# A change to a kernel

A Trainium2 kernel in raw Bass. Each change is traced through the code before it is run; then its result is given, and at the end why.

## The inputs

From the reference program:

~~~python
kernel_name = 'mk_sandwich_d1_jaxref_r8_bdc7f3'
_drawn_inputs = setup_inputs
def setup_inputs(seed: int=0):
    np.random.seed(seed)
    _w = jnp.asarray
    def _L0_attn_setup():
        import jax, jax.numpy as jnp
        import numpy as np
        B, T, C = (64, 32, 128)
        N_HEAD, HEAD_SIZE, KV_RANK = (16, 64, 128)
        BLOCK_SIZE = 32
        key = jax.random.key(seed)
        ks = jax.random.split(key, 5)
        HD = N_HEAD * HEAD_SIZE
        def init(k, shape):
            fan_in = shape[0]
            bound = 1.0 / np.sqrt(fan_in)
            return jax.random.uniform(k, shape, jnp.float32, -bound, bound)
        return {'x': jax.random.normal(ks[0], (B, T, C), jnp.float32), 'w_kv_down': init(ks[1], (C, KV_RANK)), 'w_kv_up': init(ks[2], (KV_RANK, 2 * HD)), 'w_q': init(ks[3], (C, HD)), 'w_out': init(ks[4], (HD, C))}
    _L0_attn_in = _L0_attn_setup()
    def _L0_ffn_setup():
        import jax, jax.numpy as jnp
        import numpy as np
        B, S, D, F, E = (1, 128, 128, 512, 8)
        EPS = 1e-05
        def _sublayer(xs, g, b, W1e, b1e, W2e, b2e):
            mu = jnp.mean(xs, axis=-1, keepdims=True)
            var = jnp.mean(jnp.square(xs - mu), axis=-1, keepdims=True)
            h = (xs - mu) * jax.lax.rsqrt(var + EPS) * g + b
            return xs + jax.nn.relu(h @ W1e.T + b1e) @ W2e.T + b2e
        key = jax.random.key(seed)
        ks = jax.random.split(key, 4)
        x = jax.random.normal(ks[0], (B, S, D), jnp.float32)
        centroids = jax.random.normal(ks[1], (E, D), jnp.float32) * 0.1
        gamma = jnp.ones((E, D), jnp.float32)
        beta = jnp.zeros((E, D), jnp.float32)
        W1 = jax.random.normal(ks[2], (E, F, D), jnp.float32) * 0.02
        b1 = jnp.zeros((E, F), jnp.float32)
        W2 = jax.random.normal(ks[3], (E, D, F), jnp.float32) * 0.02
        b2 = jnp.zeros((E, D), jnp.float32)
        return {'x': x, 'centroids': centroids, 'gamma': gamma, 'beta': beta, 'W1': W1, 'b1': b1, 'W2': W2, 'b2': b2}
    _L0_ffn_in = _L0_ffn_setup()
    _d = {'L0_attn_x': _L0_attn_in['x'], 'L0_attn_w_kv_down': _L0_attn_in['w_kv_down'], 'L0_attn_w_kv_up': _L0_attn_in['w_kv_up'], 'L0_attn_w_q': _L0_attn_in['w_q'], 'L0_attn_w_out': _L0_attn_in['w_out'], 'L0_ffn_centroids': _L0_ffn_in['centroids'], 'L0_ffn_gamma': _L0_ffn_in['gamma'], 'L0_ffn_beta': _L0_ffn_in['beta'], 'L0_ffn_W1': _L0_ffn_in['W1'], 'L0_ffn_b1': _L0_ffn_in['b1'], 'L0_ffn_W2': _L0_ffn_in['W2'], 'L0_ffn_b2': _L0_ffn_in['b2']}
    _x0 = _d['L0_attn_x']
    _d['L0_attn_x'] = jax.random.normal(jax.random.fold_in(jax.random.key(seed), 1), (32, 256, 128), dtype=_x0.dtype)
    del _x0
    return _d
def setup_inputs(seed=0):
    import zlib
    import numpy as np
    out = dict(_drawn_inputs(seed))
    spreads = {'L0_ffn_gamma': (1.0, 0.6),
     'L0_ffn_beta': (0.0, 2.0),
     'L0_ffn_b1': (0.0, 0.755),
     'L0_ffn_b2': (0.0, 0.1)}
    factors = {}
    for name, (base, spread) in spreads.items():
        noise = np.random.default_rng([zlib.crc32(name.encode()), seed]).standard_normal(out[name].shape)
        drawn = base * np.exp(spread * noise) if base else spread * noise
        out[name] = jnp.asarray(drawn.astype(out[name].dtype))
    for name, factor in factors.items():
        out[name] = (out[name] * factor).astype(out[name].dtype)
    return out
~~~

## The kernel

This version passes the check below. Parts that the changes do not touch are left out, as marked.

~~~python
from contextlib import ExitStack
import concourse.bass as bass
from concourse import mybir
ALU = mybir.AluOpType
ACT = mybir.ActivationFunctionType
AX = mybir.AxisListType
F32 = mybir.dt.float32
F32R = mybir.dt.float32r
BF16 = mybir.dt.bfloat16
U32 = mybir.dt.uint32
I32 = mybir.dt.int32
P = 128
EPS = 1e-5
MASKED = -3.0e38
C_RSTD = 128
C_SHIFT = 129
C_RSTD2 = 130
C_SCORE = 131
C_ID = 132
ROW = 136
NOWHERE = 1 << 20
QCOLS = ((0, P), (P, 3 * P))
def block_kernel(nc, x, wd_t, wup, wq_t, wo, cent_t, gamma_t, beta_t, ffn_w, out):
    ntok, C = x.shape
    T = 256
    NB = ntok // T
    HD = wup.shape[1] // 2
    D = 64
    NH = HD // D
    E = cent_t.shape[1]
    FB = ffn_w.shape[2] // (2 * P)
    PAIRS = NH // 2
    SLOTS = 2 * PAIRS
    ITERS = NB // 2
    PAD = 2 * T
    REGION = ntok + T
    TILES = ntok // T + E - 1
    TILES += -TILES % 8
    assert C == P and PAIRS == 8 and NB % 2 == 0 and ITERS >= 2
    rows = nc.dram_tensor("routed_rows", [E * REGION + T, ROW], F32, kind="Internal").ap()
    with ExitStack() as ctx:
        def sb(name, shape, dt=F32):
            return ctx.enter_context(nc.sbuf_tensor(name, shape, dt))
        def ps(name, shape, dt=F32):
            return ctx.enter_context(nc.psum_tensor(name, shape, dt))
        def sem(name):
            return ctx.enter_context(nc.semaphore(name))
        psT = ps("psT", [P, 2, T])
        psS = ps("psS", [P, 2, 512])
        psP = ps("psP", [P, 2, 512])
        psZU = ps("psZU", [P, 2, 512])
        psZ = psZU[:, 0, :].rearrange("p (h q) -> p h q", h=2)
        psU = psZU[:, 1, :]
        psM = ps("psM", [P, 512])
        psB = (psP[:, :, 0:P], psZU[:, :, 0:P])
        psPh = psP[:, :, 0:384].rearrange("p e (n c) -> p e n c", c=64)
        def by_half(buf, b):
            return buf[:, b].rearrange("p h (k e c) -> p e (h k) c", k=3, e=2)
        qk_hi = sb("qk_hi", [P, PAIRS, 2, P], F32R)
        qk_lo = sb("qk_lo", [P, PAIRS, 2, P], F32R)
        b_hi = sb("b_hi", [P, NH, P], F32R)
        b_lo = sb("b_lo", [P, NH, P], F32R)
        cent = sb("cent", [P, E])
        gam = sb("gam", [P, E])
        bet = sb("bet", [P, E])
        wx = sb("wx", [P, E, 2 * FB * P + FB + 1])
        B1, W2 = FB * P, FB * P + FB
        ident = sb("ident", [P, P])
        mask = sb("mask", [P, 384])
        before = sb("before", [P, P], BF16)
        onesb = sb("onesb", [P, P], BF16)
        neg_half = sb("neg_half", [P, 2])
        eps_t = sb("eps_t", [P, 2])
        rev_e = sb("rev_e", [P, E])
        iota_i = sb("iota_i", [P, E], I32)
# ... lines 76 to 80 left out
        rs1 = sb("rs1", [P, 2])
        xn = sb("xn", [P, 2, P])
        xk_hi = sb("xk_hi", [P, 2, 2, P], F32R)
        xk_lo = sb("xk_lo", [P, 2, 2, P], F32R)
        xt_hi = sb("xt_hi", [P, 2, T], F32R)
        xt_lo = sb("xt_lo", [P, 2, T], F32R)
        t_hi = sb("t_hi", [P, 2, 2, T], F32R)
        t_lo = sb("t_lo", [P, 2, 2, T], F32R)
# ... lines 89 to 107 left out
        w3 = sb("w3", [P, 3, 2])
        fn = sb("fn", [P, 2, P])
        ft = sb("ft", [P, T])
        hitr = sb("hitr", [P, 2, E])
        oh = sb("oh", [P, 2, E], BF16)
# ... lines 113 to 122 left out
        names = """w_loaded q_loaded o_loaded ffnw_loaded ones_ready ident_ready consts_ready k_done k_hi_done q_done q_hi_done qk_split v_done v_copied b_done b_hi_done b_split
            bias_done bias_added weights_ready
            x_loaded xr_loaded st1_done mv1_done ve1_done rs1_done xn_ready xk_hi_done xn_tr xt_hi_done x_split xk_split
            t_ready t_hi_done t_split s_ready nmax_ready probs_ready rinv_ready norm_ready pt_ready p_hi_done p_split
            z_ready z_hi_done z_split u_done u_copied a_tr st2_done mv2_done ve2_done rs2_done a_norm x1_ready
            st3_done mv3_done r3_steps f_ready f_tr ft_ready scored argmax_steps onehot_ready ranked dest_steps
            dest_ready rows_written row_done"""
        S = {n: sem(n) for n in names.split()}
        FU = 8
        W1W = FB * P + FB
        WW = W1W + FB * P + 1
# ... lines 134 to 175 left out
        def hinted_loop(eng, first, end):
            return nc.Fori(first, end, engines=bass.OrderedEngineSet([eng.engine]), hint_back_edge=True)
        def ffn_phases(eng, slot):
            for s in range(FU):
                slot(0, 0, s, lambda lag: s >= lag)
            with hinted_loop(eng, 1, TILES // FU) as it:
                m0 = eng.snap(it * FU)
                n0 = eng.snap(it * 16)
                for s in range(FU):
                    slot(m0, n0, s, lambda lag: True)
            for s in range(5):
                slot(TILES, TILES // FU * 16, s, lambda lag: s < lag)
        def pad(eng, experts):
            eng.wait_ge(S["ends_ready"], 1)
            for e in experts:
                row = eng.value_load(ends[0:1, e:e + 1], min_val=0, max_val=(e + 1) * REGION - PAD)
                eng.dma_start(rows[bass.ds(row, PAD), :].rearrange("(t p) c -> p t c", p=P),
                              padr[:]).then_inc(S["pad_stored"], 16)
        def ffn_sp(sp):
            sp.wait_ge(S["table_ready"], 1)
            def slot(m0, n0, s, live):
                if not live(0):
                    return
                if live(FU):
                    sp.wait_ge(stored[s], n0 + n0)
                row = sp.value_load(table[0:1, bass.ds(m0 + s, 1), 0], min_val=0, max_val=E * REGION)
                if s == 0 and not live(FU):
                    sp.wait_ge(S["rows_written"], 16 + 32 * NB)
                    sp.wait_ge(S["pad_stored"], 16 * E)
                sp.dma_start(fin[:, s], rows[bass.ds(row, T), :].rearrange("(t p) c -> p t c", p=P)
                             ).then_inc(f_loaded[s], 16)
# ... lines 207 to 281 left out
        def ffn_dve(dve):
            v = nc.vector
            k = [0]
            def link(ins):
                k[0] += 1
                ins.then_inc(S["table_steps"], 1)
                dve.wait_ge(S["table_steps"], k[0])
# ... lines 289 to 309 left out
            def slot(m0, n0, s, live):
# ... lines 311 to 333 left out
                if live(4):
# ... lines 335 to 338 left out
                    for t in range(2):
                        last = v.tensor_scalar(on[:, t, :], gg[:, b, t, :], gmv[:, b, t, 0:1], grs[:, b, t:t + 1],
                                               ALU.subtract, ALU.mult)
                    last.then_inc(S["on_ready"], 1)
                if live(3):
# ... lines 344 to 368 left out
        def ffn_pool(pool):
            g = nc.gpsimd
            def slot(m0, n0, s, live):
                if live(4):
                    m, b, sf = m0 + s - 4, (s - 4) % 2, (s - 4) % FU
                    pool.wait_ge(S["on_ready"], m + 1)
                    if live(6):
                        pool.wait_ge(stored[(s - 6) % FU], n0 + n0 + (32 if s >= 6 else 0))
                    g.tensor_tensor(res[:, b], on[:], fin[:, sf, :, 0:P], ALU.add).then_inc(S["res_ready"], 1)
                if live(3):
# ... lines 379 to 392 left out
        FFN = {"sp": ffn_sp, "pe": ffn_pe, "act": ffn_act, "dve": ffn_dve, "pool": ffn_pool}
        block = ctx.enter_context(nc.Block())
        def wait_apart(eng, what, value):
            if not isinstance(value, int):
                eng.compute_val(value)
            eng.wait_ge(S["x_loaded"], 16)
            eng.wait_ge(what, value)
        B_SLOTS = HD // P // 2
        def setup_slot(s, live):
            return s < B_SLOTS and not live(s + 1)
        def phases(eng, slot):
            for s in range(SLOTS):
                slot(0, 0, s, lambda lag: s >= lag, lambda d: s // PAIRS >= d)
            if ITERS > 2:
                with hinted_loop(eng, 1, ITERS - 1) as it:
# ... lines 408 to 411 left out
            for s in range(SLOTS):
                slot((ITERS - 1) * SLOTS, NB - 2, s, lambda lag: True,
                     lambda d: s // PAIRS - d < 2)
            for s in range(SLOTS):
                slot(ITERS * SLOTS, NB, s, lambda lag: s < lag, lambda d: s // PAIRS < d)
        @block.sync
        def _(sp):
            def load_x(buf, bpar, b, done):
                src = x[bass.ds(b * T, T), :].rearrange("(t p) c -> p t c", p=P)
                sp.dma_start(buf[:, bpar], src).then_inc(done, 16)
            load_x(xin, 0, 0, S["x_loaded"])
            for dst_, src in ((wd_s[:], wd_t), (wup_s[:], wup)):
                sp.dma_start(dst_, src).then_inc(S["w_loaded"], 16)
            sp.dma_start(wq_s[:], wq_t).then_inc(S["q_loaded"], 16)
            sp.dma_start(wo_s[:], wo).then_inc(S["o_loaded"], 16)
            sp.wait_ge(S["x_loaded"], 16)
            load_x(xin, 1, 1, S["x_loaded"])
            for dst_, src in ((cent[:], cent_t), (gam[:], gamma_t), (bet[:], beta_t),
                              (wx[:, 0:E // 2], ffn_w[:, 0:E // 2]), (wx[:, E // 2:], ffn_w[:, E // 2:])):
                sp.dma_start(dst_, src).then_inc(S["ffnw_loaded"], 16)
            def slot(g0, b0, s, live, live_b):
                r, db = s % PAIRS, s // PAIRS
                if r == 0 and live_b(-2):
                    sp.wait_ge(S["xn_ready"], b0 + db + 1)
                    sp.wait_ge(S["x_loaded"], 16 * (b0 + db + 2))
                    load_x(xin, db, b0 + db + 2, S["x_loaded"])
                if r == 3 and live_b(1):
                    if live_b(2):
                        sp.wait_ge(S["x1_ready"], b0 + db - 1)
                    load_x(xres, (db - 1) % 2, b0 + db - 1, S["xr_loaded"])
                if not live(0) and s == 6:
                    pad(sp, range(0, E // 2))
            phases(sp, slot)
            FFN["sp"](sp)
        @block.tensor
        def _(pe):
            mm = nc.tensor.matmul
            pe.wait_ge(S["ones_ready"], 1)
            for _ in range(44):
# ... lines 451 to 457 left out
            for j in range(HD // P):
                last = nc.tensor.transpose(psP[:, j // 4, (j % 4) * P:(j % 4 + 1) * P], wq_s[:, j, :], ident[:])
                if j % 4 == 3:
                    last.then_inc(S["q_done"], 1)
            def values():
                for j in range(HD // P):
                    last = mm(psZU[:, j // 4, (j % 4) * P:(j % 4 + 1) * P], wup_s[:, HD + j * P:HD + (j + 1) * P],
                              wd_s[:], start=True, stop=True)
                    if j % 4 == 3:
                        last.then_inc(S["v_done"], 1)
                pe.wait_ge(S["o_loaded"], 16)
            def head_matrices(j):
                pe.wait_ge(S["v_copied"], j // 4 + 1)
                if j < 2:
                    pe.wait_ge(S["qk_split"], 4)
                    pe.wait_ge(S["v_copied"], 2)
                else:
                    pe.wait_ge(S["b_split"], j - 1)
                for e in range(2):
                    h = slice(64 * e, 64 * e + 64)
                    last = mm(psB[j % 2][:, e, :], v_t[h, j, :], wo_s[h, j, :], start=True, stop=True)
                last.then_inc(S["b_done"], 1)
            def turn_x():
                for t in range(2):
                    last = nc.tensor.transpose(psM[:, t * P:(t + 1) * P], xn[:, t, :], ident[:])
                last.then_inc(S["xn_tr"], 1)
            pe.wait_ge(S["xn_ready"], 1)
            turn_x()
            pe.wait_ge(S["qk_split"], 3)
            def first_bias(experts):
                for e in experts:
                    for j in range(FB):
                        last = mm(psT[:, 0, e * FB + j:e * FB + j + 1], wx[:, e, j * P:(j + 1) * P], bet[:, e:e + 1],
                                  start=True, stop=True)
                last.then_inc(S["bias_done"], 1)
            def scores(tb):
                for q, (a, z) in enumerate(QCOLS):
                    for n, (qq, kk) in enumerate(((t_lo, t_hi), (t_hi, t_lo), (t_hi, t_hi))):
                        for e in range(2):
                            h = slice(64 * e, 64 * e + 64)
                            last = mm(psS[:, e, a:z], qq[h, tb, 0, q * P:(q + 1) * P], kk[h, tb, 1, 0:z - a],
                                      start=(n == 0), stop=(n == 2))
                            if q == 1 and n == 2:
                                last.then_inc(S["s_ready"], 1)
            def slot(g0, b0, s, live, live_b):
                r, db = s % PAIRS, s // PAIRS
                if live(0):
                    if r == 0:
                        pe.wait_ge(S["x_split"], b0 + db + 1)
                    if live(1):
                        pe.wait_ge(S["t_split"], g0 + s)
                    for m in range(2):
                        mm(psT[:, m, :], qk_lo[:, r, m, :], xt_hi[:, db, :], start=True, stop=False)
                        mm(psT[:, m, :], qk_hi[:, r, m, :], xt_lo[:, db, :], start=False, stop=False)
                        last = mm(psT[:, m, :], qk_hi[:, r, m, :], xt_hi[:, db, :], start=False, stop=True)
                    last.then_inc(S["t_ready"], 1)
                if s == B_SLOTS and not live(s + 1):
                    pe.wait_ge(S["b_split"], HD // P)
                if live(4):
                    freed = g0 + s - 4
                    if not isinstance(freed, int):
                        pe.compute_val(freed)
                    wait_apart(pe, S["norm_ready"], g0 + s - 3)
                    if live(5):
                        pe.wait_ge(S["p_split"], freed)
                    for n in range(6):
                        h, k = n // 3, n % 3
                        for e in range(2):
                            half = slice(64 * e, 64 * e + 64)
                            last = nc.tensor.transpose(psP[:, e, 64 * n:64 * n + 64],
                                                       prob[half, s % 4, h, k * P:(k + 1) * P], ident[half, half])
                            if n == 5:
                                last.then_inc(S["pt_ready"], 1)
                if setup_slot(s, live):
                    if s == 0:
                        values()
                    head_matrices(2 * s)
                    head_matrices(2 * s + 1)
                if live(1):
                    pe.wait_ge(S["t_split"], g0 + s)
                    if live(2):
                        pe.wait_ge(S["nmax_ready"], 2 * (g0 + s - 1))
                    scores((s - 1) % 2)
                if r == 6 and live_b(2):
# ... lines 542 to 547 left out
                if live(5):
                    zb, zx = (s - 5) % 2, ((s - 5) // PAIRS) % 2
                    pe.wait_ge(S["p_split"], g0 + s - 4)
                    if (s - 5) % PAIRS == 0:
                        pe.wait_ge(S["xk_split"], b0 + (s - 5) // PAIRS + 1)
                    if live(6):
                        pe.wait_ge(S["z_split"], g0 + s - 5)
# ... lines 555 to 562 left out
                if live(6):
                    ub, ur = (s - 6) % 2, (s - 6) % PAIRS
                    pe.wait_ge(S["z_split"], g0 + s - 5)
                    if ur == 0 and live(6 + PAIRS):
                        pe.wait_ge(S["u_copied"], b0 + (s - 6) // PAIRS)
                    for h in range(2):
                        hh = 2 * ur + h
                        for n, (bb, zz) in enumerate(((b_lo, z_hi), (b_hi, z_lo), (b_hi, z_hi))):
                            last = mm(psU[:, 0:T], bb[:, hh, :], zz[:, ub, h, :],
                                      start=(ur == 0 and h == 0 and n == 0),
                                      stop=(ur == PAIRS - 1 and h == 1 and n == 2))
                    last.then_inc(S["u_done"], 1)
                if s == SLOTS - 1 and not live_b(2):
                    pe.wait_ge(S["ffnw_loaded"], 5 * 16)
                if not live(0) and 1 <= s <= E // 2:
                    first_bias(range(s - 1, s))
                if not live(0) and s == 7:
                    first_bias(range(E // 2, E))
                if r == 1 and live_b(-1):
                    pe.wait_ge(S["xn_ready"], b0 + db + 2)
                    if live_b(2):
                        pe.wait_ge(S["a_norm"], b0 + db - 1)
                    turn_x()
                if r == 3 and live_b(2):
                    pe.wait_ge(S["f_ready"], b0 + db - 1)
                    if live_b(-1):
                        pe.wait_ge(S["x_split"], b0 + db + 2)
                    else:
                        pe.wait_ge(S["a_norm"], b0 + db - 1)
                    for t in range(2):
                        last = nc.tensor.transpose(psM[:, t * P:(t + 1) * P], fn[:, t, :], ident[:])
                    last.then_inc(S["f_tr"], 1)
                if r == 4 and live_b(2):
                    pe.wait_ge(S["ft_ready"], b0 + db - 1)
                    for t in range(2):
                        last = mm(psM[:, t * E:(t + 1) * E], ft[:, t * P:(t + 1) * P], cent[:], start=True, stop=True)
                    last.then_inc(S["scored"], 1)
                if r == 6 and live_b(1):
                    pe.wait_ge(S["u_copied"], b0 + db)
                    if live_b(2):
                        pe.wait_ge(S["dest_steps"], 2 * (b0 + db - 1))
                    elif live_b(-1):
                        pe.wait_ge(S["x_split"], b0 + db + 2)
                    for t in range(2):
                        last = nc.tensor.transpose(psM[:, t * P:(t + 1) * P], at[:, t * P:(t + 1) * P], ident[:])
                    last.then_inc(S["a_tr"], 1)
            phases(pe, slot)
            FFN["pe"](pe)
        @block.scalar
        def _(act):
            cp = lambda o, i: nc.scalar.activation(o, i, ACT.Copy)
            for n in range(2):
                act.wait_ge(S["k_done"], n + 1)
                cp(qk_hi[:, 4 * n:4 * n + 4, 1, :], psS[:, n, :].rearrange("p (j c) -> p j c", j=4)
                   ).then_inc(S["k_hi_done"], 1)
            def query_top(n):
                act.wait_ge(S["q_done"], n + 1)
                nc.scalar.activation(qk_hi[:, 4 * n:4 * n + 4, 0, :], psP[:, n, :].rearrange("p (j c) -> p j c", j=4),
                                     ACT.Copy, scale=float(D) ** -0.5).then_inc(S["q_hi_done"], 1)
            query_top(0)
            def values_copy():
                for n in range(2):
                    act.wait_ge(S["v_done"], n + 1)
                    cp(v_t[:, 4 * n:4 * n + 4, :].rearrange("p j c -> p (j c)"), psZU[:, n, :]
                       ).then_inc(S["v_copied"], 1)
            def matrices_top(j):
                act.wait_ge(S["b_done"], j + 1)
                cp(b_hi[:, 2 * j:2 * j + 2, :], psB[j % 2]).then_inc(S["b_hi_done"], 1)
            def xt_top(par):
                cp(xt_hi[:, par, :], psM[:, 0:T]).then_inc(S["xt_hi_done"], 1)
            act.wait_ge(S["xn_tr"], 1)
            xt_top(0)
            query_top(1)
            def slot(g0, b0, s, live, live_b):
                r, db = s % PAIRS, s // PAIRS
                def exps(h, lag):
                    pb = (s - lag) % 4
                    act.wait_ge(S["nmax_ready"], 2 * (g0 + s - lag) + 1 + h)
                    for q, (a, z) in enumerate(QCOLS):
                        last = nc.scalar.activation(prob[:, pb, h, a:z], nscore[:, (s - lag) % 2, h, a:z], ACT.Exp,
                                                    bias=nmax[:, pb, h, q:q + 1], scale=-1.0,
                                                    accum_out=rsum[:, pb, h, q:q + 1])
                    last.then_inc(S["probs_ready"], 1)
                if r == 2 and live_b(-1):
                    act.wait_ge(S["xn_tr"], b0 + db + 2)
                    if live_b(1):
                        act.wait_ge(S["s_ready"], 2 * PAIRS * (b0 + db))
                    xt_top((db + 1) % 2)
                if r == 4 and live_b(2):
                    act.wait_ge(S["f_tr"], b0 + db - 1)
                    cp(ft[:], psM[:, 0:T]).then_inc(S["ft_ready"], 1)
                if r == 6 and live_b(1):
                    act.wait_ge(S["u_done"], PAIRS * (b0 + db))
                    if live_b(2):
                        act.wait_ge(S["a_tr"], b0 + db - 1)
                    cp(at[:], psU[:, 0:T]).then_inc(S["u_copied"], 1)
                if not live(0) and s == 6:
                    pad(act, range(E // 2, E))
                if not live(0) and s == 7:
                    act.wait_ge(S["bias_done"], E // 2 + 1)
                    for e in range(E):
                        last = nc.scalar.activation(wx[:, e, 0:FB * P], wx[:, e, 0:FB * P], ACT.Copy,
                                                    scale=gam[:, e:e + 1])
                    last.then_inc(S["weights_ready"], 1)
                if live(0):
                    act.wait_ge(S["t_ready"], g0 + s + 1)
                    if live(2):
                        act.wait_ge(S["s_ready"], 2 * (g0 + s - 1))
                    cp(t_hi[:, s % 2], psT[:]).then_inc(S["t_hi_done"], 1)
                if live(4):
                    act.wait_ge(S["pt_ready"], 2 * (g0 + s - 3))
                    if live(6):
                        act.wait_ge(S["z_ready"], g0 + s - 5)
                    cp(by_half(p_hi, s % 2), psPh).then_inc(S["p_hi_done"], 1)
                if setup_slot(s, live):
                    if s == 0:
                        values_copy()
                    matrices_top(2 * s)
                    matrices_top(2 * s + 1)
                if live(2):
                    exps(1, 2)
                if live(1):
                    exps(0, 1)
                if live(5):
                    act.wait_ge(S["z_ready"], g0 + s - 4)
                    if live(7):
                        act.wait_ge(S["u_done"], g0 + s - 6)
                    cp(z_hi[:, (s - 5) % 2], psZ[:]).then_inc(S["z_hi_done"], 1)
            phases(act, slot)
            FFN["act"](act)
        @block.vector
        def _(dve):
            v = nc.vector
            def stats(src, st, st_done):
                for t in range(2):
                    last = v.bn_stats(st[:, t, :], src(t))
                last.then_inc(st_done, 1)
            def aggregate(st, mv, st_done, mv_done, n):
                wait_apart(dve, st_done, n)
                for t in range(2):
                    last = v.bn_aggr(mv[:, t, :], st[:, t, :])
                last.then_inc(mv_done, 1)
            def normalise(dst_, src, mv, rs, done):
                for t in range(2):
                    last = v.tensor_scalar(dst_(t), src(t), mv[:, t, 0:1], rs(t), ALU.subtract, ALU.mult)
                last.then_inc(done, 1)
            def prep_stats(par, n):
                dve.wait_ge(S["x_loaded"], 16 * n)
                stats(lambda t: xin[:, par, t, :], st1, S["st1_done"])
            def prep_turned(par, n):
                dve.wait_ge(S["xt_hi_done"], n)
                v.tensor_tensor(xt_lo[:, par, :], psM[:, 0:T], xt_hi[:, par, :].bitcast(F32),
                                ALU.subtract).then_inc(S["x_split"], 1)
            dve.memset(pay[:], 0.0)
            prep_stats(0, 1)
            aggregate(st1, mv1, S["st1_done"], S["mv1_done"], 1)
            def key_rest(n):
                dve.wait_ge(S["k_hi_done"], n + 1)
                hi = qk_hi[:, 4 * n:4 * n + 4, 1, :].bitcast(F32)
                v.tensor_tensor(qk_lo[:, 4 * n:4 * n + 4, 1, :], psS[:, n, :].rearrange("p (j c) -> p j c", j=4), hi,
                                ALU.subtract).then_inc(S["qk_split"], 1)
            def query_rest(n):
                dve.wait_ge(S["q_hi_done"], n + 1)
                hi = qk_hi[:, 4 * n:4 * n + 4, 0, :].bitcast(F32)
                v.scalar_tensor_tensor(qk_lo[:, 4 * n:4 * n + 4, 0, :],
                                       psP[:, n, :].rearrange("p (j c) -> p j c", j=4), float(D) ** -0.5, hi,
                                       ALU.mult, ALU.subtract).then_inc(S["qk_split"], 1)
            dve.wait_ge(S["rs1_done"], 1)
            normalise(lambda t: xn[:, t, :], lambda t: xin[:, 0, t, :], mv1, lambda t: rs1[:, t:t + 1], S["xn_ready"])
            key_rest(0)
            key_rest(1)
            query_rest(0)
            def matrices_rest(j):
                dve.wait_ge(S["b_hi_done"], j + 1)
                v.tensor_tensor(b_lo[:, 2 * j:2 * j + 2, :], psB[j % 2], b_hi[:, 2 * j:2 * j + 2, :].bitcast(F32),
                                ALU.subtract).then_inc(S["b_split"], 1)
            prep_turned(0, 1)
            query_rest(1)
            def slot(g0, b0, s, live, live_b):
                misc_early(g0, b0, s, live, live_b)
                route(b0, s, live_b, 0)
                if live(0):
                    dve.wait_ge(S["t_hi_done"], g0 + s + 1)
                    v.tensor_tensor(t_lo[:, s % 2], psT[:], t_hi[:, s % 2].bitcast(F32),
                                    ALU.subtract).then_inc(S["t_split"], 1)
                route(b0, s, live_b, 1)
                if setup_slot(s, live):
                    matrices_rest(2 * s)
                    matrices_rest(2 * s + 1)
                def score_max(h):
                    p1, n1 = (s - 1) % 4, (s - 1) % 2
                    wait_apart(dve, S["s_ready"], 2 * (g0 + s - 1) + 1 + h)
                    for q, (a, z) in enumerate(QCOLS):
                        last = v.tensor_tensor_reduce(nscore[:, n1, h, a:z], psS[:, h, a:z], mask[:, a:z],
                                                      -1.0, -MASKED, ALU.add, ALU.min, nmax[:, p1, h, q:q + 1])
                    last.then_inc(S["nmax_ready"], 1)
                if live(1):
                    score_max(0)
                route(b0, s, live_b, 2)
                if live(4):
                    dve.wait_ge(S["p_hi_done"], g0 + s - 3)
                    v.tensor_tensor(by_half(p_lo, s % 2), psPh, by_half(p_hi, s % 2).bitcast(F32),
                                    ALU.subtract).then_inc(S["p_split"], 1)
                route(b0, s, live_b, 3)
                if live(1):
                    score_max(1)
                route(b0, s, live_b, 4)
                if live(2):
                    p2 = (s - 2) % 4
                    dve.wait_ge(S["probs_ready"], 2 * (g0 + s - 1))
                    v.reciprocal(rinv[:, p2].rearrange("p h q -> p (h q)"),
                                 rsum[:, p2].rearrange("p h q -> p (h q)")).then_inc(S["rinv_ready"], 1)
                misc_late(g0, b0, s, live, live_b)
                if live(5):
                    dve.wait_ge(S["z_hi_done"], g0 + s - 4)
                    v.tensor_tensor(z_lo[:, (s - 5) % 2], psZ[:], z_hi[:, (s - 5) % 2].bitcast(F32),
                                    ALU.subtract).then_inc(S["z_split"], 1)
            def route(b0, s, live_b, k):
                r, db = s % PAIRS, s // PAIRS
                if r not in (5, 6) or not live_b(2):
                    return
                n = b0 + db - 2
                scv = psM[:, 0:2 * E].rearrange("p (t e) -> p t e", t=2)
                dsv = psM[:, 3 * E:5 * E].rearrange("p (t e) -> p t e", t=2)
                first = psM[:, 5 * E:5 * E + 2]
                best = pay[:, db, :, C_SCORE]
                if r == 5:
                    if k == 0:
                        dve.wait_ge(S["scored"], n + 1)
                        v.tensor_reduce(best, scv, AX.X, ALU.max).then_inc(S["argmax_steps"], 1)
                    elif k == 1:
                        dve.wait_ge(S["argmax_steps"], 3 * n + 1)
                        for t in range(2):
                            last = v.scalar_tensor_tensor(hitr[:, t, :], scv[:, t, :], best[:, t:t + 1], rev_e[:],
                                                          ALU.is_ge, ALU.mult)
                        last.then_inc(S["argmax_steps"], 1)
                    elif k == 2:
                        dve.wait_ge(S["argmax_steps"], 3 * n + 2)
                        v.tensor_reduce(first, hitr[:], AX.X, ALU.max).then_inc(S["argmax_steps"], 1)
                    elif k == 3:
                        dve.wait_ge(S["argmax_steps"], 3 * n + 3)
                        v.tensor_tensor(oh[:], rev_e[:].unsqueeze(1).broadcast_to([P, 2, E]),
                                        first.unsqueeze(2).broadcast_to([P, 2, E]),
                                        ALU.is_equal).then_inc(S["onehot_ready"], 1)
                else:
                    if k == 2:
                        dve.wait_ge(S["ranked"], n + 1)
                        v.tensor_tensor(dsv, scv, base[:, db, :].unsqueeze(1).broadcast_to([P, 2, E]), ALU.add)
                        v.tensor_tensor(base[:, 1 - db, :], psM[:, 2 * E:3 * E], base[:, db, :],
                                        ALU.add).then_inc(S["dest_steps"], 1)
                    elif k == 3:
                        dve.wait_ge(S["dest_steps"], 2 * n + 1)
                        v.tensor_tensor(dsel[:], dsv, oh[:], ALU.mult).then_inc(S["dest_steps"], 1)
                    elif k == 4:
                        dve.wait_ge(S["dest_steps"], 2 * n + 2)
                        v.tensor_reduce(dst[:, db, :], dsel[:], AX.X, ALU.max).then_inc(S["dest_ready"], 1)
                        if db == 0 and not live_b(0):
                            v.tensor_copy(ends[:], base[:, 1 - db, :]).then_inc(S["ends_ready"], 1)
            def misc_early(g0, b0, s, live, live_b):
                r, db = s % PAIRS, s // PAIRS
                if not live(0) and s == 9:
                    dve.wait_ge(S["bias_done"], E // 2 + 1)
                    b1v = wx[:, :, B1:W2]
                    v.tensor_tensor(b1v, psT[:, 0, 0:E * FB].rearrange("p (e j) -> p e j", e=E), b1v,
                                    ALU.add).then_inc(S["bias_added"], 1)
                if r == 2 and live_b(2):
                    aggregate(st3, mv3, S["st3_done"], S["mv3_done"], b0 + db - 1)
                if r == 2 and live_b(-1):
                    prep_turned((db + 1) % 2, b0 + db + 2)
                if r == 3 and live_b(-2):
                    dve.wait_ge(S["xn_ready"], b0 + db + 2)
                    prep_stats(db, b0 + db + 3)
                if r == 7 and live_b(1):
                    dve.wait_ge(S["a_tr"], b0 + db)
                    stats(lambda t: psM[:, t * P:(t + 1) * P], st2, S["st2_done"])
            def misc_late(g0, b0, s, live, live_b):
                r, db = s % PAIRS, s // PAIRS
                if r == 0 and live_b(2):
                    n = b0 + db - 1
                    dve.wait_ge(S["rs2_done"], n)
                    normalise(lambda t: an[:, t, :], lambda t: psM[:, t * P:(t + 1) * P], mv2,
                              lambda t: rs2[:, t:t + 1], S["a_norm"])
                if r == 0 and not live(s + 1) and not live_b(1):
                    prep_stats(1, 2)
                    aggregate(st1, mv1, S["st1_done"], S["mv1_done"], 2)
                if r == 1 and live_b(2):
                    n = b0 + db - 1
# ... lines 850 to 859 left out
        def _(pool):
            g = nc.gpsimd
            def inv_sqrt(dst_, ve, src, mv_done, ve_done, done, n):
                pool.wait_ge(mv_done, n)
                g.tensor_tensor(ve[:], src, eps_t[:], ALU.add).then_inc(ve_done, 1)
                pool.wait_ge(ve_done, n)
                g.tensor_tensor(dst_, ve[:], neg_half[:], ALU.pow).then_inc(done, 1)
            def prep_split(par, n):
                wait_apart(pool, S["xn_ready"], n)
                g.tensor_copy(xk_hi[:, par], xn[:]).then_inc(S["xk_hi_done"], 1)
                pool.wait_ge(S["xk_hi_done"], n)
                g.tensor_tensor(xk_lo[:, par], xn[:], xk_hi[:, par].bitcast(F32),
                                ALU.subtract).then_inc(S["xk_split"], 1)
            steps = ctx.enter_context(nc.semaphore("const_steps"))
            nst = [0]
            def step(ins):
                nst[0] += 1
                ins.then_inc(steps, 1)
                pool.wait_ge(steps, nst[0])
            g.memset(onesb[:], 1.0).then_inc(S["ones_ready"], 1)
            step(g.memset(neg_half[:], -0.5))
            step(g.memset(eps_t[:], EPS))
            step(g.memset(ident[:], 0.0))
            g.affine_select(ident[:], ident[:], [[-1, P]], ALU.not_equal, 1.0, base=0,
                            channel_multiplier=1).then_inc(S["ident_ready"], 1)
            step(g.memset(mask[:], 0.0))
# ... lines 886 to 908 left out
            prep_split(0, 1)
            def normalise(dst_, src, mv, rs, done):
                for t in range(2):
                    last = g.tensor_scalar(dst_(t), src(t), mv[:, t, 0:1], rs(t), ALU.subtract, ALU.mult)
                last.then_inc(done, 1)
            def prep_rstd(n):
                inv_sqrt(rs1[:], ve1, mv1[:, :, 1], S["mv1_done"], S["ve1_done"], S["rs1_done"], n)
            def prep_norm(par, n):
                wait_apart(pool, S["rs1_done"], n)
                pool.wait_ge(S["xk_split"], n - 1)
                normalise(lambda t: xn[:, t, :], lambda t: xin[:, par, t, :], mv1,
                          lambda t: rs1[:, t:t + 1], S["xn_ready"])
            def slot(g0, b0, s, live, live_b):
                r, db = s % PAIRS, s // PAIRS
                if r == 0 and not live(s + 1) and not live_b(1):
                    prep_rstd(2)
                    prep_norm(1, 2)
                if r == 0 and live_b(2):
                    inv_sqrt(rs2[:], ve2, mv2[:, :, 1], S["mv2_done"], S["ve2_done"], S["rs2_done"], b0 + db - 1)
                if r == 1 and live_b(2):
                    n = b0 + db - 1
                    pool.wait_ge(S["a_norm"], n)
                    pool.wait_ge(S["xr_loaded"], 16 * n)
                    g.tensor_tensor(pay[:, db, :, 0:P], an[:], xres[:, db], ALU.add).then_inc(S["x1_ready"], 1)
                k = [6 * (b0 + db - 2) + (0 if r == 2 else 2)]
                def link(ins):
                    k[0] = k[0] + 1
                    ins.then_inc(S["r3_steps"], 1)
                    pool.wait_ge(S["r3_steps"], k[0])
                rs3 = pay[:, db, :, C_RSTD]
                if r == 2 and live_b(2):
# ... lines 940 to 943 left out
                    wait_apart(pool, S["r3_steps"], 6 * n + 2)
                    normalise(lambda t: fn[:, t, :], lambda t: pay[:, db, t, 0:P], mv3,
                              lambda t: pay[:, db, t, C_RSTD:C_RSTD + 1], S["f_ready"])
                if r == 3 and live_b(2):
                    pool.wait_ge(S["rows_written"], 16 + 32 * (b0 + db - 2))
# ... lines 949 to 958 left out
                if r == 5 and live_b(-1):
                    if live_b(1):
                        wait_apart(pool, S["z_ready"], PAIRS * (b0 + db))
                    prep_split((db + 1) % 2, b0 + db + 2)
                if r == 6 and live_b(-2):
                    prep_norm(db, b0 + db + 3)
                if r == 7 and live_b(2):
                    if not live(0) and db == 1:
                        pool.wait_ge(S["pad_stored"], 16 * E)
                    wait_apart(pool, S["dest_ready"], b0 + db - 1)
# ... lines 969 to 983 left out
def kernel(L0_attn_x, L0_attn_w_kv_down, L0_attn_w_kv_up, L0_attn_w_q, L0_attn_w_out, L0_ffn_centroids,
# ... lines 985 to 989 left out
    C = shape[-1]
    HD = L0_attn_w_q.shape[1]
    E, F, _ = L0_ffn_W1.shape
# ... lines 993 to 1010 left out
    args = [nc.dram_tensor(k, a.shape, mybir.dt.from_np(a.dtype), kind="ExternalInput").ap()
            for k, a in arrays.items()]
    out = nc.dram_tensor("out", arrays["x"].shape, F32, kind="ExternalOutput").ap()
# ... lines 1014 to 1017 left out
~~~

## The check

Each version is built for the chip and then run in the instruction-level simulator with its race detector on. The run must end, and the outputs must be finite and agree with the reference within bounds. A version can fail by a data race, a semaphore race, a deadlock, NaN or inf, wrong values, a read of memory that it has not written, or a refusal by the build. The simulator fills memory that was never written with NaN and refuses most reads of bytes that still belong to an earlier tile.

## Change 1, to the kernel above

~~~diff
--- before.py
+++ after.py
@@ -54,6 +54,9 @@
         psM = ps("psM", [P, 512])
         psB = (psP[:, :, 0:P], psZU[:, :, 0:P])
         psPh = psP[:, :, 0:384].rearrange("p e (n c) -> p e n c", c=64)
+        psPx = psP[:, :, 384:512].rearrange("p e (t c) -> p t e c", t=2)
+        def by_turn(buf):
+            return buf.rearrange("p (t e c) -> p t e c", t=2, e=2)
         def by_half(buf, b):
             return buf[:, b].rearrange("p h (k e c) -> p e (h k) c", k=3, e=2)
         qk_hi = sb("qk_hi", [P, PAIRS, 2, P], F32R)
@@ -481,6 +484,12 @@
                 for t in range(2):
                     last = nc.tensor.transpose(psM[:, t * P:(t + 1) * P], xn[:, t, :], ident[:])
                 last.then_inc(S["xn_tr"], 1)
+            def turn_halves(src, done):
+                for t in range(2):
+                    for e in range(2):
+                        half = slice(64 * e, 64 * e + 64)
+                        last = nc.tensor.transpose(psPx[:, t, e, :], src[half, t, :], ident[half, half])
+                last.then_inc(done, 1)
             pe.wait_ge(S["xn_ready"], 1)
             turn_x()
             pe.wait_ge(S["qk_split"], 3)
@@ -515,11 +524,23 @@
                     pe.wait_ge(S["b_split"], HD // P)
                 if live(4):
                     freed = g0 + s - 4
+                    turned = b0 + db + 2
+                    routed = b0 + db - 1
                     if not isinstance(freed, int):
                         pe.compute_val(freed)
+                        pe.compute_val(turned)
+                        pe.compute_val(routed)
                     wait_apart(pe, S["norm_ready"], g0 + s - 3)
                     if live(5):
                         pe.wait_ge(S["p_split"], freed)
+                    if r == 3 and live_b(-1):
+                        pe.wait_ge(S["x_split"], turned)
+                    if r == 2 and live_b(-1):
+                        pe.wait_ge(S["xn_ready"], turned)
+                        turn_halves(xn, S["xn_tr"])
+                    if r == 4 and live_b(2):
+                        pe.wait_ge(S["f_ready"], routed)
+                        turn_halves(fn, S["f_tr"])
                     for n in range(6):
                         h, k = n // 3, n % 3
                         for e in range(2):
@@ -578,22 +599,18 @@
                     first_bias(range(s - 1, s))
                 if not live(0) and s == 7:
                     first_bias(range(E // 2, E))
-                if r == 1 and live_b(-1):
-                    pe.wait_ge(S["xn_ready"], b0 + db + 2)
-                    if live_b(2):
-                        pe.wait_ge(S["a_norm"], b0 + db - 1)
+                if s == 1 and not live(2):
+                    pe.wait_ge(S["xn_ready"], 2)
                     turn_x()
-                if r == 3 and live_b(2):
+                if r == 3 and live_b(2) and not live(0):
                     pe.wait_ge(S["f_ready"], b0 + db - 1)
-                    if live_b(-1):
-                        pe.wait_ge(S["x_split"], b0 + db + 2)
-                    else:
-                        pe.wait_ge(S["a_norm"], b0 + db - 1)
+                    pe.wait_ge(S["a_norm"], b0 + db - 1)
                     for t in range(2):
                         last = nc.tensor.transpose(psM[:, t * P:(t + 1) * P], fn[:, t, :], ident[:])
                     last.then_inc(S["f_tr"], 1)
                 if r == 4 and live_b(2):
                     pe.wait_ge(S["ft_ready"], b0 + db - 1)
+                    pe.wait_ge(S["a_norm"], b0 + db - 1)
                     for t in range(2):
                         last = mm(psM[:, t * E:(t + 1) * E], ft[:, t * P:(t + 1) * P], cent[:], start=True, stop=True)
                     last.then_inc(S["scored"], 1)
@@ -643,12 +660,10 @@
                                                     bias=nmax[:, pb, h, q:q + 1], scale=-1.0,
                                                     accum_out=rsum[:, pb, h, q:q + 1])
                     last.then_inc(S["probs_ready"], 1)
-                if r == 2 and live_b(-1):
-                    act.wait_ge(S["xn_tr"], b0 + db + 2)
-                    if live_b(1):
-                        act.wait_ge(S["s_ready"], 2 * PAIRS * (b0 + db))
-                    xt_top((db + 1) % 2)
-                if r == 4 and live_b(2):
+                if s == 2 and not live(3):
+                    act.wait_ge(S["xn_tr"], 2)
+                    xt_top(1)
+                if r == 4 and live_b(2) and not live(0):
                     act.wait_ge(S["f_tr"], b0 + db - 1)
                     cp(ft[:], psM[:, 0:T]).then_inc(S["ft_ready"], 1)
                 if r == 6 and live_b(1):
@@ -671,8 +686,18 @@
                     cp(t_hi[:, s % 2], psT[:]).then_inc(S["t_hi_done"], 1)
                 if live(4):
                     act.wait_ge(S["pt_ready"], 2 * (g0 + s - 3))
+                    if r == 2 and live_b(-1):
+                        act.wait_ge(S["xn_tr"], b0 + db + 2)
+                        if live_b(1):
+                            act.wait_ge(S["s_ready"], 2 * PAIRS * (b0 + db))
+                    if r == 4 and live_b(2):
+                        act.wait_ge(S["f_tr"], b0 + db - 1)
                     if live(6):
                         act.wait_ge(S["z_ready"], g0 + s - 5)
+                    if r == 2 and live_b(-1):
+                        cp(by_turn(xt_hi[:, (db + 1) % 2, :]), psPx).then_inc(S["xt_hi_done"], 1)
+                    if r == 4 and live_b(2):
+                        cp(by_turn(ft[:]), psPx).then_inc(S["ft_ready"], 1)
                     cp(by_half(p_hi, s % 2), psPh).then_inc(S["p_hi_done"], 1)
                 if setup_slot(s, live):
                     if s == 0:
@@ -763,6 +788,12 @@
                     dve.wait_ge(S["p_hi_done"], g0 + s - 3)
                     v.tensor_tensor(by_half(p_lo, s % 2), psPh, by_half(p_hi, s % 2).bitcast(F32),
                                     ALU.subtract).then_inc(S["p_split"], 1)
+                    if s % PAIRS == 2 and live_b(-1):
+                        db = s // PAIRS
+                        par = (db + 1) % 2
+                        dve.wait_ge(S["xt_hi_done"], b0 + db + 2)
+                        v.tensor_tensor(by_turn(xt_lo[:, par, :]), psPx, by_turn(xt_hi[:, par, :]).bitcast(F32),
+                                        ALU.subtract).then_inc(S["x_split"], 1)
                 route(b0, s, live_b, 3)
                 if live(1):
                     score_max(1)
@@ -827,8 +858,8 @@
                                     ALU.add).then_inc(S["bias_added"], 1)
                 if r == 2 and live_b(2):
                     aggregate(st3, mv3, S["st3_done"], S["mv3_done"], b0 + db - 1)
-                if r == 2 and live_b(-1):
-                    prep_turned((db + 1) % 2, b0 + db + 2)
+                if s == 2 and not live(3):
+                    prep_turned(1, 2)
                 if r == 3 and live_b(-2):
                     dve.wait_ge(S["xn_ready"], b0 + db + 2)
                     prep_stats(db, b0 + db + 3)
~~~

### Trace

1. The hunks in order.
 - psPx is columns 384:512 of both psP banks, viewed (t, e, c) with c=64. by_turn views 256 columns as (t, e, c).
 - turn_halves makes four half-partition transposes into psPx.
 - PE live(4): new waits on x_split (r=3), xn_ready (r=2) and f_ready (r=4), two turn_halves calls and two compute_val calls.
 - PE: in the slots, the psM turn of xn stays only at s=1 of the first phase, and the psM turn of fn only in the tail. The score matmul gains a wait on a_norm.
 - ACT: the psM copies shrink the same way, and copies psPx -> xt_hi and psPx -> ft enter live(4).
 - DVE: in the slots, prep_turned stays only at s=2 of the first phase, and the xt_lo subtraction moves after p_lo.

2. Shapes. `psP[:, :, 384:512]` is [128, 2, 128], so t=2 gives c=64. psPh ends at column 384, so the two do not overlap. `psPx[:, t, e, :]` is [128, 64], and `src[half, t, :]` is [64, 128] with `ident[half, half]`, the same form as the prob transposes. Token 128t+64e+c lands in by_turn's column 128t+64e+c, so the values are in the right places. Free strides are 64, 512, 1 in PSUM and 128, 64, 1 in SBUF: three free dimensions, as psPh and by_half have. DVE takes one PSUM input (psPx) and one SBUF input, and ACT reads PSUM in fp32. All legal.

3. Do two row tiles write one bank? The Trainium skill's PSUM page says different row tiles may not write one bank at once. Half e=0 always goes to bank psP[:,0] and e=1 to psP[:,1], in the new transposes and the old. Each bank sees one row tile. No group accumulates in psP, so cleared written-bits harm nothing.

4. Which slots run which path, with PAIRS=8?
 - First phase, s=1: live(2) is false, so turn_x runs and xn_tr becomes 2. At s=2 live(3) is false, so ACT's xt_top(1) and DVE's prep_turned(1, 2) run. live(4) is false there, so nothing runs twice.
 - First phase, s=10: live(4), db=1, turned=3. xn_tr and xt_hi_done go to 3, and x_split to 3.
 - Middle, b0=2: s=2 gives 4, s=10 gives 5.
 - Last full pass: live_b(-1) holds only for db=0, giving NB. s=10 is silent.
 - Tail: live_b(-1) is false everywhere, and live(2) at s=1 and live(3) at s=2 are true, so the special cases stay silent.
 The counts have no gap.

5. The same for f_tr. First phase: live_b(2) is false. Middle with b0=2: s=4 gives routed=1, s=12 gives 2. The last pass ends at NB-2. In the tail live(0) is false, so s=3 and s=11 take the psM path for NB-1 and NB. s=4 and s=12 have live(4) false, so ACT's live(4) copy is off and the `not live(0)` copy runs. Each count is produced once.

6. Is psPx free when PE writes it? Before slot r=2 or r=4, `pe.wait_ge(S["p_split"], freed)` covers the previous slot's p reads. live(5) holds in every slot that turns. After slot r=2, DVE reads psPx after p_split, so p_split alone would not protect slot r=3. The line `if r == 3 and live_b(-1): pe.wait_ge(S["x_split"], turned)` does: slot 11 waits for 3, slot 3 of the middle with b0=2 for 4. After slot r=4 the only psPx reader is ACT's ft copy. PE waits ft_ready in that same slot before scoring, so slot 5 is ordered.

7. Bank conflicts between ACT and DVE in psP. At r=2 ACT waits pt_ready and xn_tr, copies xt_hi, then p_hi. DVE waits p_hi_done and reads psPh, then psPx after xt_hi_done. ACT's next psP read needs pt_ready of slot 3, which PE gives only after x_split. At r=4 ACT does ft, then p_hi, and DVE starts after p_hi_done; ScalarE is strict FIFO. PE's writes of both regions finish before ACT's waits pass. No overlap.

8. The removed psM waits.
 - a_norm before turn_x: psM's last contents are the a_tr transposes, read by DVE up to a_norm at r=0. The next psM write is scored at r=4, now behind `pe.wait_ge(S["a_norm"], b0 + db - 1)`. With b0=2, s=4 this is 1, the same block.
 - x_split before the fn turn: it guarded xt reads of psM, and steady xt reads are no longer there.
 - At s=14 of the first phase the a_tr write waits x_split 3, which covers the read for count 2. Later ones wait dest_steps.
 - Tail s=3 and s=11: a_norm NB-1 and NB are waited. The intervening route reads end before a_tr through dest_steps.

9. Can xn be overwritten before the later turn? prep_norm runs at Pool r=6. For db=0 of the first phase it follows rs1_done 3, whose statistics DVE starts at s=3 after prep_turned at s=2, hence after xn_tr 2. The aggregate itself lies in unprinted lines, but rs1 cannot be formed without those statistics. From s=13 on Pool waits z_ready 8(b0+db), given in PE slot r=4, after the turn at r=2. fn is rewritten at Pool r=2 of the next block, after Pool's dest_ready wait at r=7, which follows scored and so the turn at r=4.

10. xt_hi and ft reuse. ACT keeps the s_ready wait of 16(b0+db), so all t matmuls on the old parity are done before xt_hi changes. DVE's xt_lo follows xt_hi_done. ft is rewritten after f_tr, issued by PE after the previous scored matmuls, which complete in order.

11. Is there a cycle? PE slot 2 waits xn_ready from Pool's previous r=6. PE slot 3 waits x_split from DVE slot 2. DVE slot 2 needs score_max(0), from PE slot 2, and xt_hi_done. ACT slot 2 needs pt_ready, xn_tr and z_ready of PE slot 1. All point backwards. PE slot 4 waits f_ready from Pool slot 2, which needs mv3 from DVE slot 2. ft_ready is waited after f_tr in the same PE slot, and ACT reaches it without later PE work, since its t_hi wait needs only t_ready and an older s_ready. Pool's slot 5 wait on z_ready needs PE slot 4, which asks nothing of Pool slot 5. Pool's norm_ready lines and the ranking lines are left out and unchanged.

12. compute_val on turned and routed only forms values in PE registers before wait_apart. The Trainium skill does not say how many registers that takes, and no printed line shows an excess.

13. Weighing: no fault was found. The riskiest access is DVE's late read of psPx at r=2 against PE's prob transposes of slot r=3, in the same banks. The x_split wait at r=3 closes it with matching counts. The version should pass, with small residual doubt over registers and unseen lines.

Verdict before the run: it passes the check (chance of passing: 87 in 100).

### Result

The version passed the check. It also gave the right result on a Trainium2 chip.

## Why change 1 passed

A near version failed with a data race:

~~~text
PsumBankConflict: PSUM bank conflict (core 0): DVE READ(psP) and the earlier Activation READ(psP) both use PSUM bank 3, partitions 0-31, and nothing orders them: the earlier instruction is Activation instruction #74 and engine DVE is only synchronized with Activation instructions through #73.
Prior Instruction I-3899 : ACT Activation wait:S[s_ready]>=16 out=[dt.float32r@xt_hi_set:[[512, 128], [1, 256]]] in=[dt.float32@psP_set+384:[[1024, 128], [64, 2], [512, 2], [1, 64]], 0, 1, 0] func=ActivationFunctionType.Copy  update:S[xt_hi_done]++1
[cut]
~~~

From that version to this one:

~~~diff
--- before.py
+++ after.py
@@ -687,15 +687,17 @@
                 if live(4):
                     act.wait_ge(S["pt_ready"], 2 * (g0 + s - 3))
-                    if live(6):
-                        act.wait_ge(S["z_ready"], g0 + s - 5)
-                    cp(by_half(p_hi, s % 2), psPh).then_inc(S["p_hi_done"], 1)
                     if r == 2 and live_b(-1):
                         act.wait_ge(S["xn_tr"], b0 + db + 2)
                         if live_b(1):
                             act.wait_ge(S["s_ready"], 2 * PAIRS * (b0 + db))
+                    if r == 4 and live_b(2):
+                        act.wait_ge(S["f_tr"], b0 + db - 1)
+                    if live(6):
+                        act.wait_ge(S["z_ready"], g0 + s - 5)
+                    if r == 2 and live_b(-1):
                         cp(by_turn(xt_hi[:, (db + 1) % 2, :]), psPx).then_inc(S["xt_hi_done"], 1)
                     if r == 4 and live_b(2):
-                        act.wait_ge(S["f_tr"], b0 + db - 1)
                         cp(by_turn(ft[:]), psPx).then_inc(S["ft_ready"], 1)
+                    cp(by_half(p_hi, s % 2), psPh).then_inc(S["p_hi_done"], 1)
                 if setup_slot(s, live):
                     if s == 0:
~~~

It could most easily have broken in the psP banks. The columns psPx (384:512) share both banks with psPh, so ACT and DVE now have two regions to read per bank.

In the near version ACT copied `psPh` first and signalled `p_hi_done`, then copied psPx into `xt_hi`. DVE waits only for `p_hi_done` before its p_lo subtraction, so it could read the bank during the second copy. The message says this: the earlier access is the Activation reading `psP_set+384` with output `xt_hi_set`, instruction #74, while DVE is synchronised only through #73. Its `wait:S[s_ready]>=16` fits first-phase slot 10, where `2 * PAIRS * (b0 + db)` is 16. The DVE read is likely the p_lo one; the message names no DVE instruction.

The passing version puts `cp(by_half(p_hi, s % 2), psPh)` last, after the `xt_hi` and `ft` copies. The ScalarE queue is strict FIFO, so `p_hi_done` covers every psP read that ACT makes in the slot, at most two. PE's reuse is held by `p_split`, the `x_split` wait at r=3, and `ft_ready`.

The deciding rule is in the message and on the Trainium skill's PSUM page: two engines may not access one bank and quadrant together, reads against reads included. The near version's chip behaviour was not run.

The trace in hindsight. The forecast was right. Step 7 decided it: ACT copies `xt_hi` or `ft` before p_hi, and DVE starts after `p_hi_done`, which is exactly the order the near version lacked. The recounts hold: x_split 3 at slot 11 and 4 at the next slot 3, f_tr 1 and 2 in the middle, then NB-2 after the last pass and NB-1, NB in the tail.

Step 13 named PE's reuse at r=3 as riskiest. That is a real access and is closed, but the near version broke at ACT against DVE. The pass settles step 12's doubt about registers. Steps 9 and 11 lean on left-out lines, such as those that raise `z_ready`.

To carry over. When a change puts a second region into a PSUM bank that two engines read in turn, check that the semaphore releasing the second engine comes from the first engine's last access to that bank, whatever the columns.
